# A change to a kernel

A Trainium2 kernel in raw Bass. Each change is traced through the code before it is run; then its result is given, and at the end why.

## The inputs

The reference program's inputs, by name, type and shape:

~~~text
x: float32 [1354, 256]
adj: float32 [1354, 1354]
L0_gnn_W_sa: float32 [256, 256]
L0_gnn_a_sa: float32 [1, 512]
L0_gnn_W_gcnb: float32 [256, 256]
L0_gnn_b_gcnb: float32 [256]
L0_gnn_Wa: float32 [1, 512]
L0_gnn_ba: float32 [1]
L0_gnn_Wb: float32 [1, 512]
L0_gnn_bb: float32 [1]
L0_ffn_gate_w: float32 [256, 16]
L0_ffn_routing_bias: float32 [16]
L0_ffn_w1: float32 [16, 256, 1365]
L0_ffn_w2: float32 [16, 256, 1365]
L0_ffn_w3: float32 [16, 1365, 256]
L0_ffn_sw1: float32 [256, 1365]
L0_ffn_sw2: float32 [256, 1365]
L0_ffn_sw3: float32 [1365, 256]
~~~

## The kernel

This version passes the check below. Parts that the changes do not touch are left out, as marked.

~~~python
from contextlib import ExitStack
import concourse.bass as bass
from concourse import mybir
F32 = mybir.dt.float32
F32R = mybir.dt.float32r
U32 = mybir.dt.uint32
I32 = mybir.dt.int32
ALU = mybir.AluOpType
ACT = mybir.ActivationFunctionType
AX = mybir.AxisListType
P = 128
EPS = 1e-5
ATTN_EPS = 1e-5
TOPK = 4
def cdiv(a, b):
    return -(-a // b)
def hidden_chunks(hidden):
    return [min(P, cdiv(hidden, 8) * 8 - c) for c in range(0, hidden, P)]
def graph_attention_and_routed_experts(nc, x, adjT, w_sa, w_saT, w_gcn, a_cols, attn_cols,
                                       attn_bias, gcn_bias, gate_w, routing_bias, w_ffn, hidden, out):
    NTOK, D = out.shape
    NT = x.shape[0] // P
    NPAD = NT * P
    LAST = NTOK - (NT - 1) * P
    KD = D // P
    NE = gate_w.shape[1]
    NEXP = NE + 1
    CHUNKS = hidden_chunks(hidden)
    NC = len(CHUNKS)
    PIECES = [2 * KD * w + D for w in CHUNKS]
    WCOLS = sum(PIECES)
    AT = [sum(PIECES[:j]) for j in range(NC)]
    LOW_DVE = list(range(0, NC, 4))
    LOW_POOL = [j for j in range(NC) if j % 4]
    EVEN, ODD = (NC + 1) // 2, NC // 2
    WIDE = 3
    SHARED = [WIDE] * (NT // WIDE) + ([NT % WIDE] if NT % WIDE else [])
    NSH = len(SHARED)
    BLOCK = WIDE * P
    DIGIT = 4
    PER_WORD = 24 // DIGIT
    WORDS = cdiv(NE, PER_WORD)
    LAG = 2
    MAX_ROUTED = TOPK * NTOK // P + 2 * NE
    XS_TILES = MAX_ROUTED + WIDE
    MAXB = NT
    PW = D + 1 + NE
    STAGE = 4
    GROUPS = [(0, 6), (6, 9), (9, NT)]
    GROUP_ENDS = [b - 1 for _, b in GROUPS]
    ROUTE = {7: (0, 1), 8: (2, 3), 9: (4, 5)}
    MID, LATE = (tuple(range(*g)) for g in GROUPS[1:])
    def before(j, ring):
        return max(c for c in range(NC) if c % ring == j % ring)
    xs = nc.dram_tensor("expert_inputs", [XS_TILES * P, PW], F32, kind="Internal").ap()
    sums = nc.dram_tensor("token_sums", [NPAD + P, D], F32, kind="Internal").ap()
    with ExitStack() as ctx:
        def sem(name):
            return ctx.enter_context(nc.semaphore(name))
        def sb(name, shape, dt=F32):
            return ctx.enter_context(nc.sbuf_tensor(name, shape, dt))
# ... lines 62 to 106 left out
        def gsb(name, shape, dt=F32):
            return graph.enter_context(nc.sbuf_tensor(name, shape, dt))
# ... lines 109 to 121 left out
        def rsb(name, shape, dt=F32):
            return rows.enter_context(nc.sbuf_tensor(name, shape, dt))
# ... lines 124 to 127 left out
        cwl = rsb("cwl", [P, KD, 2 * D], F32R)
        cv = rsb("cv", [P, KD, 6])
        wsT = rsb("wsT", [P, KD, D])
        ac = rsb("ac", [P, KD, 2])
# ... lines 132 to 136 left out
        def esb(name, shape, dt=F32):
            return experts.enter_context(nc.sbuf_tensor(name, shape, dt))
        WH, WL = [esb("w_high0", [P, WCOLS], F32R)], [esb("w_low0", [P, WCOLS], F32R)]
        stage = [esb(f"stage{i}", [P, max(PIECES)]) for i in range(STAGE)]
        WH += [esb("w_high1", [P, WCOLS], F32R)]
        WL += [esb("w_low1", [P, WCOLS], F32R)]
# ... lines 143 to 154 left out
        ps = [ctx.enter_context(nc.psum_tensor(f"bank{i}", [P, 512], F32)) for i in range(8)]
        A_BANK, B_BANK, Y_BANK, X_BANK = (0, 2), (1, 3), (4, 5, 6), 7
# ... lines 157 to 160 left out
        var_ready, std_ready = sem("var_ready"), sem("std_ready")
        xn1_ready, xnT_psum, xnTh_ready, xnT_ready = (
            sem("xn1_ready"), sem("xnT_psum"), sem("xnTh_ready"), sem("xnT_ready"))
        u_psum, u_ready, cwh_ready, cw_ready = sem("u_psum"), sem("u_ready"), sem("cwh_ready"), sem("cw_ready")
        node_psum, node_act, node_dve = sem("node_psum"), sem("node_act"), sem("node_dve")
        srep_ready, srow_psum, srow_ready = sem("srep_ready"), sem("srow_psum"), sem("srow_ready")
# ... lines 167 to 171 left out
        gate_psum, gate_read, chosen_ready, pos_psum = (
            sem("gate_psum"), sem("gate_read"), sem("chosen_ready"), sem("pos_psum"))
        counts_ready, slots_ready = sem("counts_ready"), sem("slots_ready")
        gshift, gexp_ready = sem("gshift"), sem("gexp_ready")
        adj_free = sem("adj_free")
        rows_filled = sem("rows_filled")
        stage_in = [sem(f"stage_in{i}") for i in range(STAGE)]
        high_dve, high_act, low_dve, low_pool = sem("high_dve"), sem("high_act"), sem("low_dve"), sem("low_pool")
        x_loaded, xT_psum, xTf_ready, xTh_ready, xT_ready = (
            sem("x_loaded"), sem("xT_psum"), sem("xTf_ready"), sem("xTh_ready"), sem("xT_ready"))
        gate_done, up_done, silu_done, h_done = sem("gate_done"), sem("up_done"), sem("silu_done"), sem("h_done")
        hh_ready, hl_ready, down_done = sem("hh_ready"), sem("hl_ready"), sem("down_done")
        meta_read, meta_ready, pos_read = sem("meta_read"), sem("meta_ready"), sem("pos_read")
        y_taken, y_stored, out_stored = sem("y_taken"), sem("y_stored"), sem("out_stored")
        rows_moved = sem("rows_moved")
        SCATTERS = NT * TOPK
        FILLS = [(r, min(4, XS_TILES - r)) for r in range(0, XS_TILES, 4)]
        def norm_bank(t):
            if t in LATE:
                return X_BANK, (t - LATE[0]) * KD * P, NT
            if t in MID:
                q = t - MID[0] + 1
                return 3 + q // 2, q % 2 * KD * P, LATE[0]
            return 3 + t % 2, 0, t + 1
        def gate_bank(t):
            if t in LATE:
                return X_BANK, (t - LATE[0]) * NE, NT
            if t in MID:
                return 5, (t - MID[0]) * NE, LATE[0]
            return 5 + t % 2, 0, t + 1
        def low_wait(eng, e, j):
            done, mine = (low_pool, LOW_POOL) if j % 4 else (low_dve, LOW_DVE)
            eng.wait_ge(done, e * len(mine) + (mine.index(j) + 1))
        def low_wait_before(eng, e, j):
            done, mine = (low_pool, LOW_POOL) if j % 4 else (low_dve, LOW_DVE)
            eng.wait_ge(done, (e - 1) * len(mine) + (mine.index(j) + 1))
        def high_wait(eng, e, j):
            if j % 2:
                eng.wait_ge(high_act, e * ODD + (j // 2 + 1))
            else:
                eng.wait_ge(high_dve, e * EVEN + (j // 2 + 1))
        def stage_wait(eng, e, j):
            uses = len(range(j % STAGE, NC, STAGE))
            eng.wait_ge(stage_in[j % STAGE], e * (16 * uses) + 16 * (j // STAGE + 1))
        def piece(buf, j):
            return buf[:, AT[j]:AT[j] + PIECES[j]]
        def raw(j):
            return stage[j % STAGE][:, 0:PIECES[j]]
        SPLIT_AT = {0: (0, 1), **{c: (c + 1,) for c in range(1, NC - 4)}, NC - 4: (NC - 3, NC - 2), NC - 3: (NC - 1,)}
        TAKE_X = (5, 7)
        X_PARTS = [(0, NT // 2), (NT // 2, NT)]
        TAKE_X_FIRST = (7, 9)
        def pieces_at(c, prep):
            return () if prep is None else SPLIT_AT.get(c, ())
        def load_words(eng, name):
            word = [eng.alloc_register(f"{name}_word{i}") for i in range(WORDS)]
            for i, w in enumerate(word):
                eng.reg_load(w, words_i[0:1, i:i + 1])
            regs = (word, *(eng.alloc_register(f"{name}_{what}") for what in ("odd", "more", "more_now")))
            take_digit(eng, regs)
            return regs
        def take_digit(eng, regs):
            word, odd_next, more_next, more_now = regs
            whole = (1 << (DIGIT * PER_WORD)) - 1
            lowest = eng.snap(word[0], min_val=0, max_val=whole)
            eng.reg_mov(odd_next, lowest & 1)
            eng.reg_mov(more_next, (lowest >> 1) & ((1 << (DIGIT - 1)) - 1))
            for i, w in enumerate(word):
                eng.reg_alu(w, w, DIGIT, ALU.logical_shift_right)
                if i + 1 < WORDS:
                    after = eng.snap(word[i + 1], min_val=0, max_val=whole)
                    eng.reg_add(w, w, (after & ((1 << DIGIT) - 1)) << (DIGIT * (PER_WORD - 1)))
        def go_on(eng, regs):
            _, _, more_next, more_now = regs
            eng.reg_mov(more_now, more_next)
            take_digit(eng, regs)
        def is_odd(eng, regs):
            return eng.snap(regs[1], min_val=0, max_val=1) > 0
        def blocks_more(eng, regs):
            return eng.snap(regs[3], min_val=0, max_val=MAXB // 2)
        block = ctx.enter_context(nc.Block())
        @block.sync
        def _(sp):
# ... lines 255 to 259 left out
            sp.dma_start(ac[:, :, :], a_cols.rearrange("(k p) n -> p k n", p=P)).then_inc(par_in, 16)
            sp.dma_start(cv[:, :, 0:4], attn_cols.rearrange("(k p) n -> p k n", p=P)).then_inc(par_in, 16)
            sp.dma_start(gatew[:, :, :], gate_w.rearrange("(k p) n -> p k n", p=P)).then_inc(par_in, 16)
            sp.dma_start(adj_sb[:, :, :], adjT.rearrange("(n p) i -> p n i", p=P)).then_inc(adj_in, 16)
# ... lines 264 to 267 left out
            for r, n in FILLS:
                sp.dma_start(xs[r * P:(r + n) * P, :].rearrange("(q p) d -> p q d", p=P),
                             fill[:, :].unsqueeze(1).to_broadcast([P, n, PW])).then_inc(rows_filled, 16)
            sp.dma_start(sums[NPAD:NPAD + P, :], fill[:, 0:D]).then_inc(y_stored, 16)
            sp.wait_ge(rows_filled, 16 * len(FILLS))
            sp.wait_ge(y_stored, 16)
            sp.wait_ge(adj_free, 1)
            def load_expert(e):
                for j in range(NC):
                    if j >= STAGE:
                        low_wait(sp, e, j - STAGE)
                    elif not (isinstance(e, int) and e == 0):
                        low_wait_before(sp, e, before(j, STAGE))
                    src = w_ffn[e, :, AT[j]:AT[j] + PIECES[j]] if isinstance(e, int) else \
                        w_ffn[bass.ds(e, 1), :, AT[j]:AT[j] + PIECES[j]].rearrange("e p n -> (e p) n")
                    sp.dma_start(raw(j), src).then_inc(stage_in[j % STAGE], 16)
            load_expert(0)
            load_expert(1)
            with sp.Fori(2, NEXP) as e:
                load_expert(e)
            sp.wait_ge(counts_ready, 1)
            total = sp.value_load(total_i[0:1, 0:1], min_val=NT + NE, max_val=NT + MAX_ROUTED)
            all_added = sp.alloc_register("all_added")
# ... lines 291 to 297 left out
        def _(pool):
# ... lines 299 to 324 left out
            def split_low(e, p, j):
                high_wait(pool, e, j)
                pool.tensor_tensor(piece(WL[p], j), raw(j), piece(WH[p], j).bitcast(F32),
                                   ALU.subtract).then_inc(low_pool, 1)
            for j in LOW_POOL:
                split_low(0, 0, j)
            pool.wait_ge(slots_ready, 1)
            pool.wait_ge(rows_filled, 16 * len(FILLS))
            for n in range(NT):
                r = LAST if n == NT - 1 else P
                for k in range(TOPK):
                    pool.indirect_dma_start(
                        out=xs[:, :], out_offset=bass.IndirectOffsetOnAxis(ap=slot_i[0:r, k, n:n + 1], axis=0),
                        in_=xn[0:r, n, :], in_offset=None).then_inc(rows_moved, 16)
            for j in LOW_POOL:
                split_low(1, 1, j)
            tile_no = pool.alloc_register("pool_tile")
            pool.reg_mov(tile_no, NT + 1)
            added = pool.alloc_register("rows_added")
            pool.reg_mov(added, 16 * SCATTERS)
            def add_rows(size):
                for t in range(size):
                    pool.wait_ge(y_taken, pool.snap(tile_no, min_val=NT + 1, max_val=NT + MAX_ROUTED))
                    pool.reg_add(tile_no, tile_no, 1)
                    pool.wait_ge(rows_moved, added)
                    pool.reg_add(added, added, 16)
                    pool.indirect_dma_start(
                        out=sums[:, :], out_offset=bass.IndirectOffsetOnAxis(ap=dest[:, t:t + 1], axis=0),
                        in_=ysb[:, t, :], in_offset=None, compute_op=ALU.add).then_inc(rows_moved, 16)
            def expert(e, p):
                if p is not None:
                    for j in LOW_POOL:
                        split_low(e + 1, p, j)
                first_odd = is_odd(pool, regs)
                go_on(pool, regs)
                with pool.If(first_odd):
                    add_rows(WIDE)
                with pool.Else():
                    add_rows(2)
                more = blocks_more(pool, regs)
                with pool.If(more > 0):
                    with pool.Fori(0, more):
                        add_rows(2)
                with pool.Else():
                    pass
            regs = load_words(pool, "pool")
            with pool.Fori(0, (NE - 2) // 2) as q:
                expert(q * 2 + 1, 0)
# ... lines 373 to 376 left out
        def _(act):
# ... lines 378 to 386 left out
            def take_srow(b):
                c, w = b * 512, min(512, NPAD - b * 512)
                act.wait_ge(srow_psum, cdiv(c + w, P))
                act.activation(srow[:, c:c + w], ps[b][:, 0:w], ACT.Copy).then_inc(srow_ready, 1)
            for n in range(NT):
                act.wait_ge(node_psum, n + 1)
                act.activation(node[:, n, 0:D], ps[3 + n % 2][:, 0:D], ACT.Copy)
                act.activation(node_adj[:, n, 0:D], ps[3 + n % 2][:, D:2 * D], ACT.Copy).then_inc(node_act, 1)
                if n >= 5 and n % 4 == 1:
                    take_srow(n // 4 - 1)
            take_srow(2)
            act.wait_ge(srow_ready, 3)
            act.wait_ge(node_dve, NT)
            def score(n):
                act.activation(e_sb[:, n, :], srow[:, :], ACT.Identity, bias=scol[:, n, 3:4]).then_inc(score_v, 1)
# ... lines 402 to 409 left out
            def split_high(e, p, j):
                stage_wait(act, e, j)
                act.activation(piece(WH[p], j), raw(j), ACT.Copy).then_inc(high_act, 1)
            def take_xT(g, half):
                act.wait_ge(xT_psum, g * 2 + (half + 1))
                if half == 0:
                    act.activation(xTf[:, :, 0:2 * P], ps[X_BANK][:, :].rearrange("p (k t) -> p k t", k=KD),
                                   ACT.Copy).then_inc(xTf_ready, 1)
                else:
                    act.activation(xTf[:, :, 2 * P:BLOCK], ps[X_BANK][:, 0:KD * P].rearrange("p (k t) -> p k t", k=KD),
                                   ACT.Copy).then_inc(xTf_ready, 1)
            def high_xT(k):
                act.activation(xTh[:, k, :], xTf[:, k, :], ACT.Copy).then_inc(xTh_ready, 1)
            act.wait_ge(att_sum, 1)
            act.activation(att[:, :, :], att[:, :, :], ACT.Sigmoid).then_inc(att_ready, 1)
            for n in range(NT):
# ... lines 426 to 429 left out
                if n == NT - 1:
                    take_xT(0, 0)
                    take_xT(0, 1)
                    act.wait_ge(xTf_ready, 2)
                    for k in range(KD):
                        high_xT(k)
# ... lines 436 to 440 left out
            def load_rows(t):
                act.dma_start(xg[:, :, :], xs[bass.ds((t - NT) * P, BLOCK), :].rearrange("(q p) d -> p q d", p=P))\
                    .then_inc(x_loaded, 16)
            def store_own(g):
                act.wait_ge(y_taken, sum(SHARED[:g + 1]))
                first_row, size = sum(SHARED[:g]) * P, SHARED[g]
                act.dma_start(sums[first_row:first_row + size * P, :].rearrange("(q p) d -> p q d", p=P),
                              ysb[:, 0:size, :]).then_inc(y_stored, 16)
            def compute(g, t, size, prep, first=False, rows_next=True, regs=None):
                if rows_next:
                    act.wait_ge(xT_psum, g * 2 + 2)
                    if not isinstance(g, int):
                        act.wait_ge(meta_read, g + (1 - NSH))
                    load_rows(t + size)
                n = size * P
                def high(c):
                    act.wait_ge(h_done, g * NC + (c + 1))
                    if c >= 2:
                        act.wait_ge(down_done, g * NC + (c - 1))
                    elif not first:
                        act.wait_ge(down_done, g * NC)
                    r = CHUNKS[c]
                    act.activation(hh[0:r, c % 2, 0:n], hid[0:r, c % 2, 0:n], ACT.Copy).then_inc(hh_ready, 1)
                for c in range(NC):
                    if c == 2 and isinstance(g, int) and g:
                        store_own(g - 1)
                    act.wait_ge(gate_done, g * NC + (c + 1))
                    if c >= 2:
                        act.wait_ge(hl_ready, g * NC + (c - 1))
                    elif not first:
                        act.wait_ge(hl_ready, g * NC)
                    r = CHUNKS[c]
                    act.activation(hid[0:r, c % 2, 0:n], ps[A_BANK[c % 2]][0:r, 0:n], ACT.Silu).then_inc(silu_done, 1)
                    if c:
                        high(c - 1)
                    if c == 3 and regs is not None:
                        go_on(act, regs)
                    for j in pieces_at(c, prep):
                        if j % 2:
                            split_high(prep[0], prep[1], j)
                    take_x = TAKE_X_FIRST if first else TAKE_X
                    if first and c == 4:
                        act.wait_ge(gshift, 1)
                        act.activation(top[:, :, 0:TOPK], top[:, :, 0:TOPK], ACT.Exp).then_inc(gexp_ready, 1)
                    if c == take_x[0]:
                        act.wait_ge(xT_ready, g * KD + KD)
                        take_xT(g + 1, 0)
                    if c == take_x[1]:
                        take_xT(g + 1, 1)
                act.wait_ge(up_done, g * NC + NC)
                act.wait_ge(xTf_ready, g * 2 + 4)
                high_xT(0)
                high(NC - 1)
                for k in range(1, KD):
                    high_xT(k)
            for g, size in enumerate(SHARED):
                if g == NSH - 1:
                    act.wait_ge(rows_moved, 16 * SCATTERS)
                compute(g, NT - size, size, (1, 1) if g == NSH - 2 else None, first=g == 0,
                        rows_next=g == NSH - 1)
            store_own(NSH - 1)
            act.wait_ge(counts_ready, 1)
            act.wait_ge(y_stored, 16 * (NSH + 1))
            block_no, tile_no = act.alloc_register("act_block"), act.alloc_register("act_tile")
            act.reg_mov(block_no, NSH)
            act.reg_mov(tile_no, NT)
            def routed(size, prep, regs=None):
                compute(act.snap(block_no, min_val=NSH, max_val=NSH + MAX_ROUTED // 2),
                        act.snap(tile_no, min_val=NT, max_val=NT + MAX_ROUTED - size), size, prep, regs=regs)
                act.reg_add(block_no, block_no, 1)
                act.reg_add(tile_no, tile_no, size)
            def expert(e, nxt):
                with act.If(is_odd(act, regs)):
                    routed(WIDE, nxt, regs)
                with act.Else():
                    routed(2, nxt, regs)
                more = blocks_more(act, regs)
                with act.If(more > 0):
                    with act.Fori(0, more):
                        routed(2, None)
                with act.Else():
                    pass
            regs = load_words(act, "act")
            with act.Fori(0, (NE - 2) // 2) as q:
                expert(q * 2 + 1, (q * 2 + 2, 0))
                expert(q * 2 + 2, (q * 2 + 3, 1))
            expert(NEXP - 2, (NEXP - 1, 0))
            expert(NEXP - 1, None)
        @block.vector
        def _(dve):
            steps = [0]
            def link(ins):
                steps[0] += 1
                ins.then_inc(dve_step, 1)
                dve.wait_ge(dve_step, steps[0])
            for i, (a, b) in enumerate(X_PARTS):
                dve.wait_ge(x_in[i], 16)
# ... lines 538 to 543 left out
            dve.tensor_scalar(rstd[:, :], mv[:, :, 1], EPS, None, ALU.add).then_inc(var_ready, 1)
            dve.wait_ge(std_ready, 1)
            link(dve.reciprocal(rstd[:, :], rstd[:, :]))
            for n in range(NT):
                dve.tensor_scalar(xn[:, n, 0:D], xres[:, n, :], mv[:, n, 0:1], rstd[:, n:n + 1],
                                  ALU.subtract, ALU.mult).then_inc(xn1_ready, 1)
            dve.wait_ge(cwh_ready, 1)
            dve.tensor_tensor(cwl[:, :, :], cw[:, :, :], cwh[:, :, :].bitcast(F32), ALU.subtract).then_inc(cw_ready, 1)
            dve.memset(node[:, :, D:D + 1], 1.0)
            for n in range(NT):
                dve.wait_ge(xnTh_ready, n + 1)
                cols = slice(n * P, (n + 1) * P)
                dve.tensor_tensor(xnTl[:, :, cols], ps[n % 4][:, 0:KD * P].rearrange("p (k t) -> p k t", k=KD),
                                  xnTh[:, :, cols].bitcast(F32), ALU.subtract).then_inc(xnT_ready, 1)
            dve.wait_ge(u_psum, 1)
            dve.tensor_copy(cv[:, :, 4:6], ps[7][:, 0:2 * KD].rearrange("p (k c) -> p k c", k=KD)).then_inc(u_ready, 1)
            for n in range(NT):
                dve.wait_ge(node_psum, n + 1)
                dve.tensor_copy(node_adj[:, n, D:D + 2], ps[5 + n % 2][:, 0:2])
                dve.tensor_copy(scol[:, n, :], ps[5 + n % 2][:, 2:6]).then_inc(node_dve, 1)
                dve.wait_ge(node_dve, n + 1)
                if n >= 2:
                    dve.wait_ge(srow_psum, n - 1)
                dve.tensor_copy(srep[:, n % 2, :], scol[:, n, 2:3].to_broadcast([P, P])).then_inc(srep_ready, 1)
            dve.wait_ge(adj_in, 16)
            def mask(n):
                dve.wait_ge(score_e, n + 1)
                dve.scalar_tensor_tensor(out=e_sb[:, n, :], in0=adj_sb[:, n, :], scalar=0.0, in1=e_sb[:, n, :],
                                         op0=ALU.not_equal, op1=ALU.mult).then_inc(e_ready, 1)
            for n in range(NT):
                dve.wait_ge(score_v, n + 1)
                dve.scalar_tensor_tensor(out=e_sb[:, n, :], in0=e_sb[:, n, :], scalar=0.01, in1=e_sb[:, n, :],
                                         op0=ALU.mult, op1=ALU.max).then_inc(score_w, 1)
                if n:
                    mask(n - 1)
# ... lines 579 to 589 left out
            def mix(n):
                pa = ps[n % 3]
                dve.wait_ge(xa_psum, n + 1)
                link(dve.tensor_scalar(small[:, n, 0:1], pa[:, D:D + 1], ATTN_EPS, None, ALU.add))
                link(dve.reciprocal(small[:, n, 1:2], small[:, n, 0:1]))
                link(dve.tensor_tensor(small[:, n, 2:3], small[:, n, 1:2], att[:, n, 0:1], ALU.mult))
                dve.scalar_tensor_tensor(out=z[:, n % 2, :], in0=pa[:, 0:D], scalar=small[:, n, 2:3],
                                         in1=xb[:, n, 0:D], op0=ALU.mult, op1=ALU.add).then_inc(z_ready, 1)
            def add_graph(n):
                dve.wait_ge(gn_ready, n + 1)
                link(dve.tensor_tensor(xres[:, n, :], xres[:, n, :], z[:, n % 2, :], ALU.add))
                link(dve.bn_stats(stats[:, n, :], xres[:, n, :]))
                link(dve.bn_aggr(mv[:, n, :], stats[:, n, :]))
                last = dve.tensor_scalar(rstd[:, n:n + 1], mv[:, n, 1:2], EPS, None, ALU.add)
                if n in GROUP_ENDS:
                    last.then_inc(var_ready, 1)
            def norm(n):
                firsts = [a for a, _ in GROUPS]
                if n in firsts:
                    q = firsts.index(n)
                    dve.wait_ge(std_ready, 2 + q)
                    part = slice(*GROUPS[q])
                    link(dve.reciprocal(rstd[:, part], rstd[:, part]))
                dve.tensor_scalar(xn[:, n, 0:D], xres[:, n, :], mv[:, n, 0:1], rstd[:, n:n + 1],
                                  ALU.subtract, ALU.mult).then_inc(xn2_ready, 1)
            def take_xT2(n):
                bank, o, count = norm_bank(n)
                dve.wait_ge(xT2_psum, count)
                dve.tensor_copy(xT2[:, n % 3, :, :], ps[bank][:, o:o + KD * P].rearrange("p (k t) -> p k t", k=KD))\
                    .then_inc(xT2_ready, 1)
            def route(n):
                bank, o, count = gate_bank(n)
                dve.wait_ge(gate_psum, count)
                dve.tensor_tensor(gates[:, n, :], ps[bank][:, o:o + NE], rbias[:, :], ALU.add).then_inc(gate_read, 1)
                dve.wait_ge(gate_read, n + 1)
                link(dve.max(top[:, n, :], gates[:, n, :]))
                link(dve.max_index(top_i[:, n, :], top[:, n, :], gates[:, n, :]))
            def low_xT(g, k):
                dve.wait_ge(xTh_ready, g * KD + (k + 1))
                dve.tensor_tensor(xTl[:, k, :], xTf[:, k, :], xTh[:, k, :].bitcast(F32), ALU.subtract)\
                    .then_inc(xT_ready, 1)
            def split(e, p, j):
                if j % 2 == 0:
                    stage_wait(dve, e, j)
                    dve.tensor_copy(piece(WH[p], j), raw(j)).then_inc(high_dve, 1)
                if j % 4 == 0:
                    high_wait(dve, e, j)
                    dve.tensor_tensor(piece(WL[p], j), raw(j), piece(WH[p], j).bitcast(F32), ALU.subtract)\
                        .then_inc(low_dve, 1)
            for i in range(NT - 1):
                mix(i)
                if i:
                    add_graph(i - 1)
                for t in ROUTE.get(i, ()):
                    norm(t)
                for t in ROUTE.get(i - 1, ()):
                    take_xT2(t)
                for t in ROUTE.get(i - 2, ()):
                    route(t)
                if i:
                    split(0, 0, i - 1)
            mix(NT - 1)
            add_graph(NT - 2)
            for j in range(NT - 2, NC):
                split(0, 0, j)
            add_graph(NT - 1)
            for t in ROUTE[NT - 2]:
                take_xT2(t)
            for t in ROUTE[NT - 3]:
                route(t)
            for k in range(KD):
                low_xT(0, k)
            for t in MID:
                norm(t)
            for t in ROUTE[NT - 2]:
                route(t)
            for t in MID:
                take_xT2(t)
            def norm_late():
                for n in LATE:
                    norm(n)
            def take_late():
                for n in MID:
                    route(n)
                for n in LATE:
                    take_xT2(n)
            def choose():
                for n in LATE:
                    route(n)
                dve.wait_ge(numbers, 9 + PER_WORD)
                dve.wait_ge(masks, 3)
# ... lines 681 to 692 left out
            def count_tiles():
                dve.wait_ge(pos_psum, 1)
                each = ps[X_BANK][:, NT * NE:2 * NT * NE].rearrange("p (n e) -> p n e", n=NT)
                for n in range(NT):
                    link(dve.tensor_tensor(base[:, n + 1, :], base[:, n, :], each[:, n, :], ALU.add))
                earlier = ps[X_BANK][:, 0:NT * NE].rearrange("p (n e) -> p n e", n=NT)
                dve.tensor_tensor(slot[:, :, :], earlier, base[:, 0:NT, :], ALU.add).then_inc(pos_read, 1)
                dve.wait_ge(pos_read, 1)
            def count_blocks():
# ... lines 702 to 717 left out
                dve.tensor_copy(words_i[:, :], words[0:1, :])
                dve.tensor_copy(total_i[:, :], total_f[0:1, :]).then_inc(counts_ready, 1)
            def find_slots():
                link(dve.tensor_tensor(slot0[:, :], tiles_to[:, :], ntile[:, :], ALU.subtract))
                link(dve.tensor_scalar(slot0[:, :], slot0[:, :], float(P), None, ALU.mult))
                link(dve.tensor_tensor(slot[:, :, :], slot[:, :, :], slot0[:, :].unsqueeze(1).to_broadcast([P, NT, NE]),
                                       ALU.add))
                link(dve.tensor_tensor(pick[:, :, :, :], onehot[:, :, :, :],
                                       slot[:, :, :].unsqueeze(1).to_broadcast([P, TOPK, NT, NE]), ALU.mult))
                link(dve.tensor_reduce(slot_k[:, :, :], pick[:, :, :, :], AX.X, ALU.add))
                link(dve.tensor_copy(slot_i[:, :, :], slot_k[:, :, :]))
# ... lines 729 to 740 left out
            ROUTING = {0: norm_late, 1: take_late, 2: choose, 4: count_tiles, 5: count_blocks, 6: find_slots, 7: weigh}
            def compute(g, t, size, e, prep, regs=None):
                n = size * P
                if e is not None:
                    dve.tensor_copy(meta[:, :, :], xg[:, :, D:PW]).then_inc(meta_read, 1)
                def low(c):
                    r = CHUNKS[c]
                    dve.wait_ge(hh_ready, g * NC + (c + 1))
                    dve.tensor_tensor(hl[0:r, c % 2, 0:n], hid[0:r, c % 2, 0:n], hh[0:r, c % 2, 0:n].bitcast(F32),
                                      ALU.subtract).then_inc(hl_ready, 1)
                for c in range(NC):
                    r = CHUNKS[c]
                    dve.wait_ge(up_done, g * NC + (c + 1))
                    dve.wait_ge(silu_done, g * NC + (c + 1))
                    dve.tensor_tensor(hid[0:r, c % 2, 0:n], hid[0:r, c % 2, 0:n], ps[B_BANK[c % 2]][0:r, 0:n], ALU.mult)\
                        .then_inc(h_done, 1)
                    if c:
                        low(c - 1)
                    if c == 3 and regs is not None:
                        go_on(dve, regs)
                    for j in pieces_at(c, prep):
                        split(prep[0], prep[1], j)
                    if isinstance(g, int) and g == 0 and c in ROUTING:
                        ROUTING[c]()
                    if e is not None and c == 4:
                        dve.wait_ge(meta_read, g + (1 - NSH))
                        dve.wait_ge(rows_moved, t * 16 + 16 * (SCATTERS - NT))
                        dve.tensor_copy(dest[:, :], meta[:, :, 0])
                        dve.tensor_copy(wcol[:, :], meta[:, :, bass.ds(e, 1)].rearrange("p q a -> p (q a)"))\
                            .then_inc(meta_ready, 1)
                low_xT(g + 1, 0)
                low(NC - 1)
                for k in range(1, KD):
                    low_xT(g + 1, k)
                dve.wait_ge(down_done, g * NC + NC)
                if e is None:
                    dve.wait_ge(y_stored, g * 16 + 16)
                    for q in range(size):
                        dve.tensor_tensor(ysb[:, q, :], ps[Y_BANK[q]][:, 0:D], xres[:, t + q, :], ALU.add)\
                            .then_inc(y_taken, 1)
                else:
                    dve.wait_ge(meta_ready, g + (1 - NSH))
                    for q in range(size):
                        dve.tensor_scalar(ysb[:, q, :], ps[Y_BANK[q]][:, 0:D], wcol[:, q:q + 1], None, ALU.mult)\
                            .then_inc(y_taken, 1)
            for g, size in enumerate(SHARED):
                compute(g, sum(SHARED[:g]), size, None, (1, 1) if g == NSH - 2 else None)
            block_no, tile_no = dve.alloc_register("dve_block"), dve.alloc_register("dve_tile")
            dve.reg_mov(block_no, NSH)
            dve.reg_mov(tile_no, NT)
            def routed(size, e, prep, regs=None):
                compute(dve.snap(block_no, min_val=NSH, max_val=NSH + MAX_ROUTED // 2),
                        dve.snap(tile_no, min_val=NT, max_val=NT + MAX_ROUTED - size), size, e, prep, regs=regs)
                dve.reg_add(block_no, block_no, 1)
                dve.reg_add(tile_no, tile_no, size)
            def expert(e, nxt):
                with dve.If(is_odd(dve, regs)):
                    routed(WIDE, e, nxt, regs)
                with dve.Else():
                    routed(2, e, nxt, regs)
                more = blocks_more(dve, regs)
                with dve.If(more > 0):
                    with dve.Fori(0, more):
                        routed(2, e, None)
                with dve.Else():
                    pass
            dve.wait_ge(counts_ready, 1)
            regs = load_words(dve, "dve")
            with dve.Fori(0, (NE - 2) // 2) as q:
                expert(q * 2 + 1, (q * 2 + 2, 0))
                expert(q * 2 + 2, (q * 2 + 3, 1))
            expert(NEXP - 2, (NEXP - 1, 0))
            expert(NEXP - 1, None)
        @block.tensor
        def _(pe):
            pe.wait_ge(masks, 1)
            def w_columns():
                pe.wait_ge(par_in, 16 * 6)
                for c in range(KD):
                    for k in range(KD):
                        last = pe.matmul(ps[7][:, 2 * c:2 * c + 2], wsT[:, k, c * P:(c + 1) * P], ac[:, k, :],
                                         start=(k == 0), stop=(k == KD - 1))
                last.then_inc(u_psum, 1)
            def transpose_xn(n):
                pe.wait_ge(xn1_ready, n + 1)
                if n >= 4:
                    pe.wait_ge(xnT_ready, n - 3)
                for k in range(KD):
                    last = pe.transpose(ps[n % 4][:, k * P:(k + 1) * P], xn[:, n, k * P:(k + 1) * P], ident[:, :])
                last.then_inc(xnT_psum, 1)
            def node_row(n):
                cols = slice(n * P, (n + 1) * P)
                pe.wait_ge(xnT_ready, n + 1)
                if n >= 2:
                    pe.wait_ge(node_act, n - 1)
                    pe.wait_ge(node_dve, n - 1)
                for k in range(KD):
                    for m, (a, w) in enumerate(((xnTh, cwh), (xnTl, cwh), (xnTh, cwl))):
                        pe.matmul(ps[3 + n % 2][:, :], a[:, k, cols], w[:, k, :],
                                  start=(k == 0 and m == 0), stop=(k == KD - 1 and m == 2))
                for k in range(KD):
                    for m, a in enumerate((xnTh, xnTl)):
                        last = pe.matmul(ps[5 + n % 2][:, 0:6], a[:, k, cols].bitcast(F32), cv[:, k, :],
                                         start=(k == 0 and m == 0), stop=(k == KD - 1 and m == 1))
                last.then_inc(node_psum, 1)
            def left_row(n):
                pe.wait_ge(srep_ready, n + 1)
                pe.matmul(ps[n // 4][:, n % 4 * P:(n % 4 + 1) * P], srep[:, n % 2, :], ident[:, :],
                          start=True, stop=True).then_inc(srow_psum, 1)
            for n in range(NT):
                transpose_xn(n)
                if n == 3:
                    w_columns()
            pe.wait_ge(u_ready, 1)
            pe.wait_ge(cw_ready, 1)
            for n in range(NT):
                node_row(n)
                if n:
                    left_row(n - 1)
            left_row(NT - 1)
            pe.wait_ge(adj_in, 16)
            pe.wait_ge(node_act, NT)
            pe.wait_ge(node_dve, NT)
            for i in range(NT):
                if i >= 2:
                    pe.wait_ge(xb_ready, i - 1)
                for n in range(NT):
                    last = pe.matmul(ps[3 + i % 2][:, 0:D + 2], adj_sb[:, n, i * P:(i + 1) * P], node_adj[:, n, :],
                                     start=(n == 0), stop=(n == NT - 1))
                last.then_inc(xb_psum, 1)
            def gate(t):
                pe.wait_ge(xT2_ready, t + 1)
                if t in ROUTE[NT - 2] or t not in MID + LATE and t >= 2:
                    pe.wait_ge(gate_read, t - 1)
                bank, o, _ = gate_bank(t)
                for k in range(KD):
                    last = pe.matmul(ps[bank][:, o:o + NE], xT2[:, t % 3, k, :], gatew[:, k, :],
                                     start=(k == 0), stop=(k == KD - 1))
                last.then_inc(gate_psum, 1)
            def transpose_norm(t):
                pe.wait_ge(xn2_ready, t + 1)
                if t < MID[0] and t >= 2:
                    pe.wait_ge(xT2_ready, t - 1)
                bank, o, _ = norm_bank(t)
                for k in range(KD):
                    last = pe.transpose(ps[bank][:, o + k * P:o + (k + 1) * P], xn[:, t, k * P:(k + 1) * P], ident[:, :])
                last.then_inc(xT2_psum, 1)
            for i in range(NT):
# ... lines 889 to 897 left out
                last.then_inc(xa_psum, 1)
                for t in ROUTE.get(i - 2, ()):
                    gate(t)
                for t in ROUTE.get(i - 1, ()):
                    if t == 0:
                        pe.wait_ge(xb_ready, NT)
                    transpose_norm(t)
            def transpose_x(half, rows):
                tiles = (0, 1) if half == 0 else (2,)
                for q in tiles:
                    for k in range(KD):
                        o = (k * len(tiles) + q % 2) * P if half == 0 else k * P
                        last = pe.transpose(ps[X_BANK][:, o:o + P], rows(q)[:, k * P:(k + 1) * P], ident[:, :])
                last.then_inc(xT_psum, 1)
            def own_rows(g):
                first = sum(SHARED[:g])
                return lambda q: xn[:, min(first + q, NT - 1), :]
            def scattered_rows(q):
                return xg[:, q, :]
            def up(p, g, c, n):
                r, at = CHUNKS[c], AT[c]
                for m, (bank, done) in enumerate(((A_BANK, gate_done), (B_BANK, up_done))):
                    terms = [(w, x, k) for w, x in ((WH, xTh), (WL, xTh), (WH, xTl)) for k in range(KD)]
                    for s, (w, x, k) in enumerate(terms):
                        if c == 0 and m == 0 and s == 2 * KD:
                            pe.wait_ge(xT_ready, g * KD + KD)
                        o = at + (m * KD + k) * r
                        last = pe.matmul(ps[bank[c % 2]][0:r, 0:n], w[p][:, o:o + r], x[:, k, 0:n],
                                         start=(s == 0), stop=(s == len(terms) - 1))
                    last.then_inc(done, 1)
            def down(p, g, c, size):
                r, o = CHUNKS[c], AT[c] + 2 * KD * CHUNKS[c]
                pe.wait_ge(hh_ready, g * NC + (c + 1))
                for q in range(size):
                    for s, w in enumerate((WL, WH)):
                        pe.matmul(ps[Y_BANK[q]][:, 0:D], hh[0:r, c % 2, q * P:(q + 1) * P], w[p][0:r, o:o + D],
                                  start=(c == 0 and s == 0), stop=False)
                pe.wait_ge(hl_ready, g * NC + (c + 1))
                for q in range(size):
                    last = pe.matmul(ps[Y_BANK[q]][:, 0:D], hl[0:r, c % 2, q * P:(q + 1) * P], WH[p][0:r, o:o + D],
                                     start=False, stop=(c == NC - 1))
                last.then_inc(down_done, 1)
            def transpose_mid():
                pe.wait_ge(xT2_ready, MID[0])
                for t in MID:
                    transpose_norm(t)
            def middle():
                pe.wait_ge(gate_read, MID[0])
                for t in MID:
                    gate(t)
                pe.wait_ge(xTf_ready, 2)
                for t in LATE:
                    transpose_norm(t)
            def gate_late():
                pe.wait_ge(xT2_ready, NT)
                for t in LATE:
                    gate(t)
            def positions():
                pe.wait_ge(masks, 3)
                pe.wait_ge(chosen_ready, 1)
                pe.wait_ge(gate_read, NT)
                picked = chosen[:, :, :].rearrange("p n e -> p (n e)")
                pe.matmul(ps[X_BANK][:, 0:NT * NE], tri[:, :], picked, start=True, stop=True)
                pe.matmul(ps[X_BANK][:, NT * NE:2 * NT * NE], ones[:, :], picked, start=True, stop=True)\
                    .then_inc(pos_psum, 1)
            ROUTING = {0: transpose_mid, 1: middle, 2: gate_late, 3: positions}
            def compute(g, t, size, p, e, next_rows, loaded, regs=None):
                first = isinstance(g, int) and g == 0
                take_x = TAKE_X_FIRST if first else TAKE_X
                pe.wait_ge(xTh_ready, g * KD + KD)
                for c in range(NC + LAG):
                    if c < NC:
                        if e is not None:
                            low_wait(pe, e, c)
                        if c == 1 and first:
                            pe.wait_ge(xT2_ready, LATE[0])
                        if c >= 2:
                            pe.wait_ge(h_done, g * NC + (c - 1))
                        up(p, g, c, size * P)
                    if first and c in ROUTING:
                        ROUTING[c]()
                    if c == 3 and regs is not None:
                        go_on(pe, regs)
                    if c == LAG and first:
                        pe.wait_ge(gate_read, LATE[0])
                    elif c == LAG:
                        pe.wait_ge(y_taken, t)
                    if c >= LAG:
                        down(p, g, c - LAG, size)
                    if c == take_x[0]:
                        if loaded:
                            pe.wait_ge(x_loaded, g * 16 + 16 * (2 - NSH))
                        elif g == 0:
                            pe.wait_ge(pos_read, 1)
                        transpose_x(0, next_rows)
                    if c == take_x[1]:
                        pe.wait_ge(xTf_ready, g * 2 + 3)
                        transpose_x(1, next_rows)
            transpose_x(0, own_rows(0))
            for t in ROUTE[NT - 2]:
                gate(t)
            pe.wait_ge(xTf_ready, 1)
            transpose_x(1, own_rows(0))
            pe.wait_ge(z_ready, NT)
            for g, size in enumerate(SHARED):
                last_own = g == NSH - 1
                compute(g, sum(SHARED[:g]), size, 0, 0 if g == 0 else None,
                        scattered_rows if last_own else own_rows(g + 1), last_own)
            block_no, tile_no = pe.alloc_register("pe_block"), pe.alloc_register("pe_tile")
            pe.reg_mov(block_no, NSH)
            pe.reg_mov(tile_no, NT)
            def routed(size, p, e, regs=None):
                compute(pe.snap(block_no, min_val=NSH, max_val=NSH + MAX_ROUTED // 2),
                        pe.snap(tile_no, min_val=NT, max_val=NT + MAX_ROUTED - size), size, p, e, scattered_rows, True, regs)
                pe.reg_add(block_no, block_no, 1)
                pe.reg_add(tile_no, tile_no, size)
            def expert(e, p):
                with pe.If(is_odd(pe, regs)):
                    routed(WIDE, p, e, regs)
                with pe.Else():
                    routed(2, p, e, regs)
                more = blocks_more(pe, regs)
                with pe.If(more > 0):
                    with pe.Fori(0, more):
                        routed(2, p, None)
                with pe.Else():
                    pass
            pe.wait_ge(counts_ready, 1)
            regs = load_words(pe, "pe")
            with pe.Fori(0, (NE - 2) // 2) as q:
                expert(q * 2 + 1, 1)
                expert(q * 2 + 2, 0)
            expert(NEXP - 2, 1)
            expert(NEXP - 1, 0)
def _layout(inputs):
    import numpy as np
    a = {k: np.asarray(v) for k, v in inputs.items()}
    n, d = a["x"].shape
    pad = cdiv(n, P) * P
    x = np.zeros((pad, d), a["x"].dtype)
    x[:n] = a["x"]
    adj = np.zeros((pad, pad), a["adj"].dtype)
    adj[:n, :n] = a["adj"].T
# ... lines 1041 to 1047 left out
    def wide(w, axis, n):
        widths = [(0, 0)] * 3
        widths[axis] = (0, n - h)
        return np.pad(w, widths)
# ... lines 1052 to 1070 left out
def kernel(**inputs):
# ... lines 1072 to 1077 left out
    for name, a in _layout(inputs).items():
        arrays[f"in_{name}"] = np.ascontiguousarray(a)
        args.append(nc.dram_tensor(f"in_{name}", a.shape, mybir.dt.from_np(a.dtype), kind="ExternalInput").ap())
    out = nc.dram_tensor("out", shape, F32, kind="ExternalOutput").ap()
# ... lines 1082 to 1086 left out
~~~

## The check

Each version is built for the chip and then run in the instruction-level simulator with its race detector on. The run must end, and the outputs must be finite and agree with the reference within bounds. A version can fail by a data race, a semaphore race, a deadlock, NaN or inf, wrong values, a read of memory that it has not written, or a refusal by the build. The simulator fills memory that was never written with NaN and refuses most reads of bytes that still belong to an earlier tile. The race detector takes semaphore waits and drains, with what follows from them, as order. Queue order serves between TensorE's matmuls and transposes, except in the row-tile case below; on another engine it does not order a compute instruction's write after an earlier compute instruction's read, whatever the distance. It also counts as data races, when nothing orders them, two engines on one PSUM bank and 32-partition quadrant, reads included; two matmuls from different row tiles of one tiling mode into one bank and quadrant; and two Pool instructions in which different Q7 cores both read or both write the same 16 partitions, the cores being counted from each operand's start partition. A wait on an engine's compute instruction covers its earlier compute instructions. Most reads of SBUF or PSUM bytes last written under another tensor's name are refused, padding included.

## Change 1, to the kernel above

~~~diff
--- before.py
+++ after.py
@@ -340,6 +340,7 @@
                 split_low(1, 1, j)
             tile_no = pool.alloc_register("pool_tile")
             pool.reg_mov(tile_no, NT + 1)
+            pool.wait_ge(y_stored, 16 * (NSH + 1))
             added = pool.alloc_register("rows_added")
             pool.reg_mov(added, 16 * SCATTERS)
             def add_rows(size):
@@ -475,6 +476,9 @@
                         high(c - 1)
                     if c == 3 and regs is not None:
                         go_on(act, regs)
+                    elif c == 3 and isinstance(g, int) and g == NSH - 2:
+                        act.wait_ge(counts_ready, 1)
+                        regs_read.append(load_words(act, "act"))
                     for j in pieces_at(c, prep):
                         if j % 2:
                             split_high(prep[0], prep[1], j)
@@ -493,14 +497,14 @@
                 high(NC - 1)
                 for k in range(1, KD):
                     high_xT(k)
+            regs_read = []
             for g, size in enumerate(SHARED):
                 if g == NSH - 1:
                     act.wait_ge(rows_moved, 16 * SCATTERS)
                 compute(g, NT - size, size, (1, 1) if g == NSH - 2 else None, first=g == 0,
                         rows_next=g == NSH - 1)
             store_own(NSH - 1)
-            act.wait_ge(counts_ready, 1)
-            act.wait_ge(y_stored, 16 * (NSH + 1))
+            regs, = regs_read
             block_no, tile_no = act.alloc_register("act_block"), act.alloc_register("act_tile")
             act.reg_mov(block_no, NSH)
             act.reg_mov(tile_no, NT)
@@ -520,7 +524,6 @@
                         routed(2, None)
                 with act.Else():
                     pass
-            regs = load_words(act, "act")
             with act.Fori(0, (NE - 2) // 2) as q:
                 expert(q * 2 + 1, (q * 2 + 2, 0))
                 expert(q * 2 + 2, (q * 2 + 3, 1))
@@ -555,8 +558,9 @@
                 cols = slice(n * P, (n + 1) * P)
                 dve.tensor_tensor(xnTl[:, :, cols], ps[n % 4][:, 0:KD * P].rearrange("p (k t) -> p k t", k=KD),
                                   xnTh[:, :, cols].bitcast(F32), ALU.subtract).then_inc(xnT_ready, 1)
-            dve.wait_ge(u_psum, 1)
-            dve.tensor_copy(cv[:, :, 4:6], ps[7][:, 0:2 * KD].rearrange("p (k c) -> p k c", k=KD)).then_inc(u_ready, 1)
+                if n == 5:
+                    dve.wait_ge(u_psum, 1)
+                    dve.tensor_copy(cv[:, :, 4:6], ps[7][:, 0:2 * KD].rearrange("p (k c) -> p k c", k=KD)).then_inc(u_ready, 1)
             for n in range(NT):
                 dve.wait_ge(node_psum, n + 1)
                 dve.tensor_copy(node_adj[:, n, D:D + 2], ps[5 + n % 2][:, 0:2])
@@ -649,16 +653,16 @@
                 if i:
                     split(0, 0, i - 1)
             mix(NT - 1)
+            for t in ROUTE[NT - 2]:
+                take_xT2(t)
             add_graph(NT - 2)
+            for k in range(KD):
+                low_xT(0, k)
+            add_graph(NT - 1)
+            for t in ROUTE[NT - 3]:
+                route(t)
             for j in range(NT - 2, NC):
                 split(0, 0, j)
-            add_graph(NT - 1)
-            for t in ROUTE[NT - 2]:
-                take_xT2(t)
-            for t in ROUTE[NT - 3]:
-                route(t)
-            for k in range(KD):
-                low_xT(0, k)
             for t in MID:
                 norm(t)
             for t in ROUTE[NT - 2]:
@@ -758,19 +762,22 @@
                         low(c - 1)
                     if c == 3 and regs is not None:
                         go_on(dve, regs)
+                    elif c == 3 and isinstance(g, int) and g == NSH - 2:
+                        dve.wait_ge(counts_ready, 1)
+                        regs_read.append(load_words(dve, "dve"))
                     for j in pieces_at(c, prep):
                         split(prep[0], prep[1], j)
                     if isinstance(g, int) and g == 0 and c in ROUTING:
                         ROUTING[c]()
                     if e is not None and c == 4:
+                        dve.wait_ge(y_stored, 16 * (NSH + 1))
                         dve.wait_ge(meta_read, g + (1 - NSH))
                         dve.wait_ge(rows_moved, t * 16 + 16 * (SCATTERS - NT))
                         dve.tensor_copy(dest[:, :], meta[:, :, 0])
                         dve.tensor_copy(wcol[:, :], meta[:, :, bass.ds(e, 1)].rearrange("p q a -> p (q a)"))\
                             .then_inc(meta_ready, 1)
-                low_xT(g + 1, 0)
                 low(NC - 1)
-                for k in range(1, KD):
+                for k in range(KD):
                     low_xT(g + 1, k)
                 dve.wait_ge(down_done, g * NC + NC)
                 if e is None:
@@ -783,8 +790,10 @@
                     for q in range(size):
                         dve.tensor_scalar(ysb[:, q, :], ps[Y_BANK[q]][:, 0:D], wcol[:, q:q + 1], None, ALU.mult)\
                             .then_inc(y_taken, 1)
+            regs_read = []
             for g, size in enumerate(SHARED):
                 compute(g, sum(SHARED[:g]), size, None, (1, 1) if g == NSH - 2 else None)
+            regs, = regs_read
             block_no, tile_no = dve.alloc_register("dve_block"), dve.alloc_register("dve_tile")
             dve.reg_mov(block_no, NSH)
             dve.reg_mov(tile_no, NT)
@@ -804,8 +813,6 @@
                         routed(2, e, None)
                 with dve.Else():
                     pass
-            dve.wait_ge(counts_ready, 1)
-            regs = load_words(dve, "dve")
             with dve.Fori(0, (NE - 2) // 2) as q:
                 expert(q * 2 + 1, (q * 2 + 2, 0))
                 expert(q * 2 + 2, (q * 2 + 3, 1))
@@ -830,7 +837,7 @@
                 last.then_inc(xnT_psum, 1)
             def node_row(n):
                 cols = slice(n * P, (n + 1) * P)
-                pe.wait_ge(xnT_ready, n + 1)
+                pe.wait_ge(xnT_ready, max(n + 1, (NT - 1 - 3) // 4 * 4 + 3 + 1))
                 if n >= 2:
                     pe.wait_ge(node_act, n - 1)
                     pe.wait_ge(node_dve, n - 1)
@@ -838,6 +845,7 @@
                     for m, (a, w) in enumerate(((xnTh, cwh), (xnTl, cwh), (xnTh, cwl))):
                         pe.matmul(ps[3 + n % 2][:, :], a[:, k, cols], w[:, k, :],
                                   start=(k == 0 and m == 0), stop=(k == KD - 1 and m == 2))
+                pe.wait_ge(u_ready, 1)
                 for k in range(KD):
                     for m, a in enumerate((xnTh, xnTl)):
                         last = pe.matmul(ps[5 + n % 2][:, 0:6], a[:, k, cols].bitcast(F32), cv[:, k, :],
@@ -851,7 +859,6 @@
                 transpose_xn(n)
                 if n == 3:
                     w_columns()
-            pe.wait_ge(u_ready, 1)
             pe.wait_ge(cw_ready, 1)
             for n in range(NT):
                 node_row(n)
@@ -978,6 +985,9 @@
                         ROUTING[c]()
                     if c == 3 and regs is not None:
                         go_on(pe, regs)
+                    elif c == 3 and isinstance(g, int) and g == NSH - 2:
+                        pe.wait_ge(counts_ready, 1)
+                        regs_read.append(load_words(pe, "pe"))
                     if c == LAG and first:
                         pe.wait_ge(gate_read, LATE[0])
                     elif c == LAG:
@@ -994,15 +1004,17 @@
                         pe.wait_ge(xTf_ready, g * 2 + 3)
                         transpose_x(1, next_rows)
             transpose_x(0, own_rows(0))
+            pe.wait_ge(xTf_ready, 1)
+            transpose_x(1, own_rows(0))
             for t in ROUTE[NT - 2]:
                 gate(t)
-            pe.wait_ge(xTf_ready, 1)
-            transpose_x(1, own_rows(0))
             pe.wait_ge(z_ready, NT)
+            regs_read = []
             for g, size in enumerate(SHARED):
                 last_own = g == NSH - 1
                 compute(g, sum(SHARED[:g]), size, 0, 0 if g == 0 else None,
                         scattered_rows if last_own else own_rows(g + 1), last_own)
+            regs, = regs_read
             block_no, tile_no = pe.alloc_register("pe_block"), pe.alloc_register("pe_tile")
             pe.reg_mov(block_no, NSH)
             pe.reg_mov(tile_no, NT)
@@ -1022,8 +1034,6 @@
                         routed(2, p, None)
                 with pe.Else():
                     pass
-            pe.wait_ge(counts_ready, 1)
-            regs = load_words(pe, "pe")
             with pe.Fori(0, (NE - 2) // 2) as q:
                 expert(q * 2 + 1, 1)
                 expert(q * 2 + 2, 0)
~~~

### Trace

**Step 1: the hunks in order.**
- Pool: a wait for `y_stored` at 16*(NSH+1) before the row adds.
- ACT compute: at c == 3 of g == NSH-2 it waits for `counts_ready` and calls `load_words`. The waits for `counts_ready` and `y_stored` ahead of the routed blocks go, and so does the late `load_words`.
- DVE: the copy of `ps[7]` into `cv[:, :, 4:6]` moves into the xnTl loop at n == 5.
- DVE tail of the graph phase: `take_xT2(4,5)`, `add_graph(9)`, `low_xT(0,k)`, `add_graph(10)`, `route(2,3)`, then the remaining splits.
- DVE compute: early `load_words`; a `y_stored` wait at c == 4 of routed blocks; `low(NC-1)` before every `low_xT(g+1,k)`.
- PE: `node_row` waits for `xnT_ready` at a raised floor; the `u_ready` wait moves inside it; early `load_words`; `transpose_x(1)` before gates 4 and 5.

**Step 2: constants.** `ROUTE[NT - 2]` must exist with MID = 6..8, and `ROUTE` has keys 7, 8, 9. `ROUTE[NT-3]` is also read. GROUPS ends at NT > 9, so NT is 10 or 11. `take_srow(2)` after n = 5 and 9, and the three srow banks, fit NT = 11. Then SHARED = [3,3,3,2], NSH = 4, LATE = (9,10). The new floor is (11-1-3)//4*4+4 = 8.

**Step 3: bank 3 under `node_row(0)`.** Formerly `u_ready` was incremented after all eleven xnTl subtractions, so PE started node rows with every transpose bank read. Is 8 enough now? Transposes use `ps[n % 4]`, so bank 3 holds n = 3 and 7. `node_row(0)` writes bank 3 after `xnT_ready` >= 8, which includes the DVE read of n = 7. DVE had waited for `xnTh_ready` >= 8 first, so the ACT pass for that tile is ordered too. `node_row(1)` writes bank 4, and the stats matmuls write banks 5 and 6, which no transpose uses. Row 8 waits for 9, row 10 for 11. The floor closes bank 3.

**Step 4: banks 0 to 2 under `left_row`.** `left_row(0)` writes bank 0, which transpose 8 also used, and 8 is not covered by the floor. However it waits for `srep_ready` >= 1. DVE writes srep after the entire xnTl loop, and a wait on an engine's compute instruction covers its earlier compute instructions. Reads of n = 8, 9, 10 from banks 0, 1, 2 are therefore finished. Closed by `pe.wait_ge(srep_ready, n + 1)`.

**Step 5: the moved u copy.** PE runs transposes 0..3, then `w_columns` (bank 7), then 4 onward. DVE at n == 5 needs `xnTh_ready` 6, hence transpose 5, which follows `w_columns`. Can a cycle form? Transpose 8 needs `xnT_ready` 5 and transpose 9 needs 6; the sixth increment comes before the u wait. Transpose 10 needs 7, after the copy, whose producer is long issued. No cycle. The copy runs once, so `u_ready` is 1. PE reads `cv` only after `pe.wait_ge(u_ready, 1)`, now placed just before the six-column matmuls; the wide matmuls before it read only xnTh, xnTl, cwh and cwl, with `cw_ready` still awaited. Columns 0:4 were covered by the `par_in` wait in `w_columns`.

**Step 6: graph tail, DVE against PE and ACT.** DVE after `mix(10)` waits in `take_xT2(4)` for `xT2_psum` 5. PE at i = 10 issues the xa matmuls, gates 2 and 3, then `transpose_norm(4)`, which needs `xn2_ready` 5 (norm(4), DVE at i = 9) and `xT2_ready` 3 (take_xT2(2), also i = 9). Gate 2 needs `gate_read` 1, from `route(0)` at i = 9. All precede. Slots: take 4 overwrites `xT2` slot 1, last read by gate 1, and take 5 slot 2, read by gate 2; both gates come before the transposes on PE, so `xT2_psum` covers them.

**Step 7: `low_xT(0,k)` before `add_graph(10)`.** It needs `xTh_ready` 1 and 2, from ACT's n = 10 iteration, which needs `xT_psum` 1 and 2. PE now does `transpose_x(0)`, waits `xTf_ready` 1, and does `transpose_x(1)` with no gate between. Those read xn tiles 0..2, normalised already. Had gates 4 and 5 remained in between, they would need `gate_read` 3 and 4 from `route(2,3)`, which now follow `low_xT`: a cycle. The PE hunk removes it. Gates 4 and 5 then get `xT2_ready` 6 and `gate_read` 4, since `route(2)` and `route(3)` follow `add_graph(10)` and need only gates 2 and 3.
Could ACT need `add_graph(10)` before `take_xT`? The old PE gates 4 and 5 depended on DVE takes after `add_graph(10)`, and ACT's second take depended on them, so `gn_ready` 11 cannot come after that take. The surrounding ACT lines are left out, and the place of its `var_ready` wait is not settled by print.

**Step 8: delayed splits.** DVE has done pieces 0..8 in the loop. The load of piece 9 needs only low 5 (Pool) and earlier ones, and 8 needs low 4, done. Only the loads from expert 1's piece 2 on need the high split of piece 10. Any ACT split up to 9 before `take_xT` is thus free of the delayed splits. Four weight buffers of about 3 KiB per chunk (if D is 256, as two halves fill bank 3) keep NC well below 16. No cycle appears.

**Step 9: end of compute.** DVE now does `low(NC-1)` first, waiting for `hh_ready`. ACT issues `high_xT(0)`, `high(NC-1)`, `high_xT(1)`, and none waits for a `low_xT` of g+1. PE's last down needs `hl_ready`, available earlier than before. The overwrite of xTl follows DVE's own wait for `up_done` g*NC+NC, after every up matmul. Fine.

**Step 10: early register loads.** `counts_ready` rises in DVE g = 0, c = 5; all three engines load at g = 2, c = 3, after waiting. Every integer-g call has regs None, so the `elif` fires once per engine; routed g is a snapped value, failing `isinstance`. `regs_read` is bound before any call, and `regs, =` unpacks one element. The wait comes before `reg_load`, so words_i is written. Nothing calls `go_on` until routed blocks, so the digits stay aligned.

**Step 11: `y_stored`.** Increments: SP's one fill plus `store_own(0..3)`, 5*16 = 80 = 16*(NSH+1). Who relied on ACT's removed wait? Pool's accumulates into `sums`: now ordered by Pool's own wait before `add_rows`. DVE's routed writes of ysb, read by the last store: now ordered by the wait at c == 4, before the tensor_scalar writes. ACT's routed instructions touch neither. Since 80 is reached only with all five DMAs landed, mixed increments cannot satisfy it early. The Trainium skill's DMA page asks for the full completion count before dependent access, and 80 is that.
Does Pool's wait block itself? `store_own(3)` needs `y_taken` 11, from own blocks on expert 0's weights; ACT's `rows_moved` wait is met by scatters Pool issued earlier, and `split_low(1,1,j)` precedes the wait. SP's expert 2 load needs only those. No cycle. At DVE c == 4 of the first routed block, `store_own(3)` is issued by ACT before its routed code.

**Step 12: weighing.** Every removed order has a substitute. The riskiest new access is `node_row(0)` writing bank 3 while DVE is still working through tiles 8..10, closed by the floor of 8 in `xnT_ready`; next is the `low_xT` order, closed by moving `transpose_x(1)` ahead of the gates. The residual doubt is the left-out ACT lines around `take_xT` and possible buffer sharing. The forecast is a pass.

Verdict before the run: it passes the check (chance of passing: 86 in 100).

### Result

The version passed the check.

## Why change 1 passed

A near version failed with a data race:

~~~text
PsumBankConflict: PSUM bank conflict (core 0): PE WRITE(bank3) and the earlier Activation READ(bank3) both use PSUM bank 3, partitions 0-31, and nothing orders them: the earlier instruction is Activation instruction #10 and engine PE is only synchronized with Activation instructions through #9.
Prior Instruction I-1044 : ACT Activation wait:S[xnT_psum]>=8 out=[dt.float32r@xnTh_set+896:[[2816, 128], [1408, 2], [1, 128]]] in=[dt.float32@bank3_set:[[512, 128], [1, 256]], 0, 1, 0] func=ActivationFunctionType.Copy  update:S[xnTh_ready]++1
[cut]
~~~

From that version to this one:

~~~diff
--- before.py
+++ after.py
@@ -838,5 +838,5 @@
             def node_row(n):
                 cols = slice(n * P, (n + 1) * P)
-                pe.wait_ge(xnT_ready, n + 1)
+                pe.wait_ge(xnT_ready, max(n + 1, (NT - 1 - 3) // 4 * 4 + 3 + 1))
                 if n >= 2:
                     pe.wait_ge(node_act, n - 1)
~~~

The easiest place to break was bank 3 at `node_row(0)`. `pe.transpose(ps[n % 4]...)` puts tiles 3 and 7 there, and `node_row(0)` writes `ps[3 + n % 2]`, the same bank. In the passing kernel, `pe.wait_ge(u_ready, 1)` stood before all node rows, and DVE raised `u_ready` only after all eleven xnTl subtractions. The change raises it after tile 5 and waits for it only after the wide matmuls.

The near version kept `pe.wait_ge(xnT_ready, n + 1)`, so row 0 asked for 1. The strongest earlier wait on PE is transpose 10's, `xnT_ready` 7, which covers tiles 0 to 6. The message names ACT instruction #10: it waits for `xnT_psum` 8 and writes xnTh at offset 896 = 7*128, so it is tile 7's read of bank 3. PE was synchronized only through #9.

The new floor is (11-1-3)//4*4+3+1 = 8. DVE's eighth increment follows its `xnTh_ready` 8 wait and its own read of tile 7, so both readers are ordered. The message gives the deciding rule, that two engines on one bank and quadrant need an order. The Trainium skill's page "PSUM — Partial Sum Buffer" says the same of the chip, for different addresses in the bank too.

The trace in hindsight. The forecast was right. Step 3 decided it: bank 3 holds tiles 3 and 7, and the floor of 8 covers the last reader. One sentence of step 11 is false: SP's load of expert 2 does not need only the splits of expert 1. For `j >= STAGE`, `low_wait(sp, e, j - STAGE)` waits for low splits of expert 2 itself, and Pool's share of those comes after its new `y_stored` wait. The conclusion stands, because that wait depends on `store_own(3)` and the own blocks, which use the weights of expert 0, and not on this load. Step 7 left open where ACT waits for `var_ready`; the pass shows that this order does not deadlock in the simulated run. Step 8's chunk count "well below 16" was an estimate, and step 2's choice of 11 tiles leaned on indirect evidence; the message confirms 11, since 1408 = 11*128. The gate cycle in step 7 is not run. Step 5's `par_in` cover rests partly on left-out loads.

To carry over. When a change raises a semaphore earlier or waits for it later, list every PSUM bank whose readers the old wait also covered, and check that the next writer of each bank still waits for its last reader on each engine.
